# A change to a kernel

A Trainium2 kernel in Tile for eight cores. Each change is traced through the code before it is run; then its result is given, and at the end why.

## The inputs

From the reference program:

~~~python
kernel_name = 'mk_prb_d1_jaxref_r8_7e4c6c'
~~~

The reference program's inputs, by name, type and shape, before any split over the cores:

~~~text
L0_attn_hidden_states: bfloat16 [4, 1024, 128]
L0_attn_Wq: bfloat16 [1024, 128]
L0_attn_Wk: bfloat16 [1024, 128]
L0_attn_Wv: bfloat16 [1024, 128]
L0_attn_Wa: bfloat16 [16, 128]
L0_attn_ba: bfloat16 [16]
L0_attn_Wb: bfloat16 [16, 128]
L0_attn_bb: bfloat16 [16]
L0_attn_conv_q_w: bfloat16 [1024, 1, 4]
L0_attn_conv_q_b: bfloat16 [1024]
L0_attn_conv_k_w: bfloat16 [1024, 1, 4]
L0_attn_conv_k_b: bfloat16 [1024]
L0_attn_conv_v_w: bfloat16 [1024, 1, 4]
L0_attn_conv_v_b: bfloat16 [1024]
L0_attn_Wg: bfloat16 [1024, 128]
L0_attn_bg: bfloat16 [1024]
L0_attn_Wo: bfloat16 [128, 1024]
L0_ffn_gate_w: bfloat16 [128, 8]
L0_ffn_gate_b: bfloat16 [8]
L0_ffn_w1: bfloat16 [8, 128, 512]
L0_ffn_b1: bfloat16 [8, 512]
L0_ffn_w2: bfloat16 [8, 512, 128]
L0_ffn_b2: bfloat16 [8, 128]
~~~

## The kernel

This version passes the check below.

~~~python
from concourse import mybir
import concourse.bass as bass
from concourse.kernels.custom_comms.mesh import tile_mesh_allgather_device
F32 = mybir.dt.float32
BF = mybir.dt.bfloat16
ALU = mybir.AluOpType
ACTF = mybir.ActivationFunctionType
AX = mybir.AxisListType
GROUP = [list(range(8))]
NEG = -30000.0
def input_shard_spec():
    b = ("core_a", "core_b")
    spec = {"L0_attn_hidden_states": (b, None, None), "L0_attn_Wo": (None, "hbm")}
    for n in ("Wq", "Wk", "Wv", "Wa", "Wb", "Wg"):
        spec["L0_attn_" + n] = ("hbm", None)
    for n in ("conv_q_w", "conv_k_w", "conv_v_w"):
        spec["L0_attn_" + n] = ("hbm", None, None)
    for n in ("conv_q_b", "conv_k_b", "conv_v_b", "bg", "ba", "bb"):
        spec["L0_attn_" + n] = ("hbm",)
    spec["L0_ffn_w1"] = ("hbm", None, None)
    spec["L0_ffn_w2"] = ("hbm", None, None)
    spec["L0_ffn_b1"] = ("hbm", None)
    spec["L0_ffn_b2"] = ("hbm", None)
    return spec
def bc(ap, shape):
    return ap.to_broadcast(shape)
def kernel(tc, ins, outs):
    nc = tc.nc
    A = {k[8:]: v for k, v in ins.items() if k.startswith("L0_attn_")}
    M = {k[7:]: v for k, v in ins.items() if k.startswith("L0_ffn_")}
    out = outs[0]
    NT = 8
    pid = nc.vector.partition_id()
    import contextlib
    st = contextlib.ExitStack()
    with st:
        P = lambda name, bufs=1: st.enter_context(tc.sbuf_pool(name=name, bufs=bufs))
        cst = P("cst")
        per = P("per")
        wk = P("wk", 2)
        w1p = P("w1p", 1)
        dr = st.enter_context(tc.tile_pool(name="dr", bufs=1, space=bass.MemoryType.DRAM))
        ps = st.enter_context(tc.psum_pool(name="ps", bufs=1))
        NB = {"n": 3, "s": 3, "g": 2}
        def psum(shape, dt=F32, tag="g"):
            return ps.tile(shape, dt, name="ps_" + tag, tag=tag, bufs=NB[tag])
        V, S, G, T = nc.vector, nc.scalar, nc.gpsimd, nc.tensor
        x = per.tile([128, NT, 128], BF, name="x")
        nc.sync.dma_start(out=x[:], in_=A["hidden_states"][0].rearrange("(n p) d -> p n d", p=128))
        wrawt = per.tile([128, 4, 4, 128], BF, name="wrawt", tag="wraw")
        wraw = {}
        cw = {}
        for n in ("k", "v", "q"):
            cw[n] = per.tile([128, 4, 4], BF, name="cw" + n)
            (nc.scalar if n == "k" else nc.gpsimd).dma_start(out=cw[n][:], in_=A[f"conv_{n}_w"].rearrange("(t p) o k -> p t (o k)", p=128))
        for n in ("k", "v", "q", "g"):
            wraw[n] = wrawt[:, "kvqg".index(n)]
            eng = nc.sync if n in "vg" else nc.scalar
            eng.dma_start(out=wraw[n], in_=A["W" + n].rearrange("(t p) d -> p t d", p=128))
        ones = cst.tile([128, 512], BF, name="ones")
        V.memset(ones[:], 1.0)
        ident = cst.tile([128, 128], BF, name="ident")
        G.affine_select(ident[:], ones[:, 0:128], pattern=[[-1, 128]], compare_op=ALU.is_equal, fill=0.0, base=0, channel_multiplier=1)
        wab = per.tile([16, 128], BF, name="wab")
        nc.sync.dma_start(out=wab[0:8, :], in_=A["Wa"][:, :])
        nc.sync.dma_start(out=wab[8:16, :], in_=A["Wb"][:, :])
        bab = per.tile([1, 16], BF, name="bab")
        nc.sync.dma_start(out=bab[:, 0:8], in_=A["ba"][None, :])
        nc.sync.dma_start(out=bab[:, 8:16], in_=A["bb"][None, :])
        brow = per.tile([128, 2, 512], BF, name="brow")
        G.memset(brow[:], 0.0)
        nc.scalar.dma_start(out=brow[0:1, 0, :], in_=A["conv_k_b"][None, :])
        nc.scalar.dma_start(out=brow[0:1, 1, :], in_=A["conv_v_b"][None, :])
        gw = per.tile([128, 8], BF, name="gw")
        nc.sync.dma_start(out=gw[:], in_=M["gate_w"][:, :])
        gb = per.tile([1, 8], BF, name="gb")
        nc.sync.dma_start(out=gb[:], in_=M["gate_b"][None, :])
        wo = per.tile([128, 4, 128], BF, name="wo")
        nc.sync.dma_start(out=wo[:], in_=A["Wo"].rearrange("d (t c) -> d t c", c=128))
        bcol_b = per.tile([128, 2, 4], BF, name="bcol_b")
        nc.gpsimd.dma_start(out=bcol_b[:, 0, :], in_=A["conv_q_b"].rearrange("(t p) -> p t", p=128))
        nc.gpsimd.dma_start(out=bcol_b[:, 1, :], in_=A["bg"].rearrange("(t p) -> p t", p=128))
        mb1b = per.tile([128, 4, 4], BF, name="mb1b")
        nc.gpsimd.dma_start(out=mb1b[:], in_=M["b1"].rearrange("e (f p) -> p e f", p=128))
        mb2 = per.tile([4, 128], BF, name="mb2")
        nc.sync.dma_start(out=mb2[:], in_=M["b2"][:, :])
        mw = per.tile([128, 2, 2048], BF, name="mw", tag="mw")
        mw1 = mw[:, 0].rearrange("p (e f) -> p e f", e=4)
        mw2 = mw[:, 1].rearrange("p (e f d) -> p e f d", e=4, f=4)
        nc.sync.dma_start(out=mw1, in_=M["w1"].rearrange("e d f -> d e f"))
        nc.sync.dma_start(out=mw2, in_=M["w2"].rearrange("e (f p) d -> p e f d", p=128))
        blk = cst.tile([128, 128], BF, name="blk")
        G.memset(blk[:], 0.0)
        G.memset(blk[0:64, 0:64], 1.0)
        G.memset(blk[64:128, 64:128], 1.0)
        tri = cst.tile([128, 128], BF, name="tri")
        G.affine_select(tri[:], blk[:], pattern=[[1, 128]], compare_op=ALU.is_ge, fill=0.0, base=0, channel_multiplier=-1)
        strl = cst.tile([128, 128], BF, name="strl")
        G.affine_select(strl[:], blk[:], pattern=[[-1, 128]], compare_op=ALU.is_gt, fill=0.0, base=0, channel_multiplier=1)
        negm = cst.tile([128, 512], BF, name="negm")
        for i in range(4):
            G.tensor_scalar(negm[:, i * 128:(i + 1) * 128], tri[:], -NEG, NEG, ALU.mult, ALU.add)
        act = {"cls": None, "prev": [], "cur": []}
        def tab(cls, bi):
            if act["cls"] != cls:
                act["prev"], act["cur"], act["cls"] = act["cur"], [], cls
            for p in act["prev"]:
                tc.add_manual_dep(bi.ins, p.ins.name, mybir.DependencyInfo(mybir.DependencyClass.NoSync, mybir.DependencyReason.DATA), reason="act table phase")
            act["cur"].append(bi)
            return bi
        def rsqrt(dst, src, shape, nm):
            y = wk.tile(shape, F32, name="rs_y" + nm, bufs=1)
            t = wk.tile(shape, F32, name="rs_t" + nm, bufs=1)
            V.tensor_scalar(y[:].bitcast(mybir.dt.int32), src.bitcast(mybir.dt.int32), -0.5, 1597463007.0, ALU.mult, ALU.add)
            for it in range(3):
                V.tensor_tensor(t[:], y[:], y[:], ALU.mult)
                V.tensor_tensor(t[:], t[:], src, ALU.mult)
                V.tensor_scalar(t[:], t[:], -0.5, 1.5, ALU.mult, ALU.add)
                V.tensor_tensor(dst if it == 2 else y[:], y[:], t[:], ALU.mult)
        stats = wk.tile([128, NT, 6], F32, name="stats")
        mv = per.tile([128, NT, 2], F32, name="mv")
        for n in range(NT):
            V.bn_stats(stats[:, n, :], x[:, n, :])
            V.bn_aggr(mv[:, n, :], stats[:, n, :])
        rstd = per.tile([128, NT], F32, name="rstd")
        vpe = wk.tile([128, NT], F32, name="vpe")
        V.tensor_scalar(vpe[:], mv[:, :, 1], 1e-5, None, ALU.add)
        rsqrt(rstd[:], vpe[:], [128, NT], "l")
        xn = per.tile([128, NT, 128], BF, name="xn", tag="xn")
        xnT = per.tile([128, 3 + 1024], BF, name="xnT")
        V.memset(xnT[:, 0:3], 0.0)
        xT = per.tile([128, 1024], BF, name="xT", tag="xn")
        for hf in range(2):
            pt = psum([128, 4, 128], BF, "s")
            for n4 in range(4):
                n = hf * 4 + n4
                V.tensor_scalar(xn[:, n, :], x[:, n, :], mv[:, n, 0:1], rstd[:, n:n + 1], ALU.subtract, ALU.mult)
                T.transpose(pt[:, n4, :], xn[:, n, :], ident[:])
            V.tensor_copy(xnT[:, 3 + hf * 512:3 + hf * 512 + 512], pt[:].rearrange("p a b -> p (a b)"))
        wabT = per.tile([128, 16], BF, name="wabT")
        pt = psum([128, 16], BF, "g")
        T.transpose(pt[:], wab[:], ident[0:16, 0:16])
        V.tensor_copy(wabT[:], pt[:])
        pz = psum([128, NT, 16], F32, "g")
        for n in range(NT):
            T.matmul(pz[:, n, :], lhsT=xnT[:, 3 + n * 128:3 + (n + 1) * 128], rhs=wabT[:], start=(n == 0), stop=False, skip_group_check=True)
            T.matmul(pz[:, n, :], lhsT=ones[0:1, 0:128], rhs=bab[:], start=False, stop=True, skip_group_check=True)
        sp = per.tile([128, NT, 16], F32, name="sp")
        z = wk.tile([128, NT, 16], F32, name="z")
        V.tensor_scalar(z[:], pz[:], -1.0, None, ALU.mult)
        az = wk.tile([128, NT, 16], F32, name="az")
        S.activation(az[:], z[:], ACTF.Abs)
        tab("e0", S.activation(az[:], az[:], ACTF.Exp, scale=-1.0))
        tab("l0", S.activation(az[:], az[:], ACTF.Ln, bias=1.0))
        V.tensor_scalar(z[:], z[:], 0.0, None, ALU.max)
        V.tensor_tensor(sp[:], z[:], az[:], ALU.add)
        la = per.tile([128, NT, 8], BF, name="la")
        V.tensor_scalar(la[:], sp[:, :, 0:8], -1.0, None, ALU.mult)
        WTt = per.tile([128, 3, 4, 4, 128], BF, name="WTt", tag="wtt")
        WT = {}
        k_ = 0
        for n in ("k", "v", "q"):
            WT[n] = WTt[:, "kvq".index(n)]
            for ct in range(4):
                dg = wk.tile([128, 4, 128], BF, name="dg", tag="GB", bufs=4)
                (V if n != "q" else G).tensor_tensor(dg[:], bc(ident[:, None, :], [128, 4, 128]), bc(cw[n][:, ct, :, None], [128, 4, 128]), ALU.mult)
                pw = psum([128, 4, 128], F32, "n")
                T.matmul(pw[:], lhsT=wraw[n][:, ct, :], rhs=dg[:], start=True, stop=True)
                if n == "v" and ct % 2:
                    V.tensor_copy(WT[n][:, :, ct, :], pw[:])
                else:
                    S.copy(WT[n][:, :, ct, :], pw[:])
                k_ += 1
        bcol = per.tile([128, 2, 4], F32, name="bcol")
        G.tensor_copy(bcol[:], bcol_b[:])
        mb1 = per.tile([128, 4, 4], F32, name="mb1")
        G.tensor_copy(mb1[:], mb1b[:])
        pg = psum([128, 2, 64], F32, "g")
        T.matmul(pg[:, 0, :], lhsT=tri[:], rhs=la[:].rearrange("p n h -> p (n h)"), start=True, stop=True)
        T.matmul(pg[:, 1, :], lhsT=strl[:], rhs=la[:].rearrange("p n h -> p (n h)"), start=True, stop=True)
        gam = per.tile([128, 2, NT, 8], F32, name="gam")
        tab("e1", S.activation(gam[:].rearrange("p a n h -> p a (n h)"), pg[:], ACTF.Exp))
        sqb = per.tile([128, NT, 8], F32, name="sqb")
        tab("e1", S.activation(sqb[:], sp[:, :, 8:16], ACTF.Exp, scale=-0.5))
        Kr = per.tile([128, NT, 512], BF, name="Kr")
        Vr = per.tile([128, NT, 512], BF, name="Vr")
        KQT = per.tile([128, 2, 4, 1024], BF, name="KQT")
        GT = per.tile([128, 4, 1024], BF, name="GT", tag="gt")
        yg = GT
        Krv = Kr[:].rearrange("p n (h d) -> p n h d", h=8)
        Vrv = Vr[:].rearrange("p n (h d) -> p n h d", h=8)
        ss = per.tile([128, NT, 8], F32, name="ss")
        rho = per.tile([128, NT, 8], F32, name="rho")
        xy = per.tile([128, 2, NT, 8], F32, name="xy")
        NH = 4
        Hbs = [per.tile([128, 4, 128], BF, name=f"Hb{i}") for i in range(NH)]
        Tec = per.tile([128, 32, 64], BF, name="Tec")
        TTec = per.tile([128, 32, 64], BF, name="TTec")
        TTe = per.tile([128, 32, 128], BF, name="TTe", tag="tte")
        Xf = [per.tile([128, 8, 128], BF, name=f"Xf{i}") for i in range(2)]
        X2f = [per.tile([128, 8, 128], BF, name=f"X2f{i}") for i in range(2)]
        TT2f = [per.tile([128, 8, 128], BF, name=f"TT2f{i}") for i in range(3)]
        AIT = per.tile([128, 32, 128], BF, name="AIT")
        PTs = [per.tile([128, 32, 128], BF, name="PT0", tag="pt0"), None]
        Es, GBs, tl, W2 = {}, {}, {}, {}
        def proj_kv(n):
            for j, w in enumerate(("k", "v")):
                pk = psum([128, 512], F32, "n")
                for k in range(4):
                    T.matmul(pk[:], lhsT=xnT[:, n * 128 + k:n * 128 + k + 128], rhs=WT[w][:, k, :, :], start=(k == 0), stop=False)
                T.matmul(pk[:], lhsT=ones[:, 0:128], rhs=brow[:, j, :], start=False, stop=True)
                tab("s0", S.activation((Kr, Vr)[j][:, n, :], pk[:], ACTF.Silu))
                if j == 0:
                    ksq = wk.tile([128, 512], BF, name="ksq")
                    G.tensor_tensor(ksq[:], Kr[:, n], Kr[:, n], ALU.mult)
                    V.tensor_reduce(ss[:, n], ksq[:].rearrange("p (h d) -> p h d", h=8), AX.X, ALU.add)
                yield
        def proj_q(hf):
            for ct in range(4):
                pq = psum([128, 512], F32, "n")
                for k in range(4):
                    T.matmul(pq[:], lhsT=WT["q"][:, k, ct, :], rhs=xnT[:, hf * 512 + k:hf * 512 + k + 512], start=(k == 0), stop=(k == 3))
                tab("s0", S.activation(KQT[:, 1, ct, hf * 512:hf * 512 + 512], pq[:], ACTF.Silu, bias=bcol[:, 0, ct:ct + 1]))
                yield
        def proj_g():
            for ct in range(4):
                for hf in range(2):
                    pq = psum([128, 512], F32, "n")
                    T.matmul(pq[:], lhsT=WgT[:, ct, :], rhs=xnT[:, 3 + hf * 512:3 + hf * 512 + 512], start=True, stop=True)
                    tab("s0", S.activation(GT[:, ct, hf * 512:hf * 512 + 512], pq[:], ACTF.Silu, bias=bcol[:, 1, ct:ct + 1]))
                    yield
        def rhos(n):
            V.tensor_scalar(ss[:, n], ss[:, n], 1e-24, None, ALU.max)
            rsqrt(rho[:, n], ss[:, n], [128, 8], "k")
            V.tensor_tensor(rho[:, n], rho[:, n], sqb[:, n], ALU.mult)
            scale(V, Krv[:, n], Krv[:, n], rho[:, n])
            scale(V, Vrv[:, n], Vrv[:, n], sqb[:, n])
            yield
        def scale(eng, dst, src, sc):
            eng.tensor_tensor(dst, src, bc(sc[:, :, None], [128, 8, 64]), ALU.mult)
        def sumsq(which, n, sq):
            pq = psum([128, 8, 64], F32, "g")
            for h in range(8):
                T.matmul(pq[:, h, :], lhsT=Es[n][:, h, :], rhs=sq[:, h, :], start=(h == 0), stop=True, skip_group_check=True)
            V.tensor_reduce(xy[:, which, n, :], pq[:], AX.X, ALU.max)
        def prepE(n, cls):
            le = wk.tile([128, 8, 128], BF, name="le", bufs=2)
            (V if n in (1, 3) else G).tensor_tensor(le[:], bc(tri[:, None, :], [128, 8, 128]), bc(la[:, n, :, None], [128, 8, 128]), ALU.mult)
            if n < 6:
                E = wk.tile([128, 8, 128], BF, name="E", bufs=5)
            else:
                E = wtb[:, 32 + (n - 6) * 8:40 + (n - 6) * 8, :]
            Es[n] = E
            for i in range(2):
                pe = psum([128, 512], F32, "g")
                T.matmul(pe[:], lhsT=strl[:], rhs=le[:, i * 4:i * 4 + 4, :], start=True, stop=False)
                T.matmul(pe[:], lhsT=ident[:], rhs=negm[:], start=False, stop=True)
                tab(cls, S.activation(E[:, i * 4:i * 4 + 4, :].rearrange("p a b -> p (a b)"), pe[:], ACTF.Exp))
            yield
            lx = wk.tile([128, 8, 64], BF, name="lx", bufs=1)
            G.tensor_copy(lx[:], bc(la[:, n, :, None], [128, 8, 64]))
            pb = psum([128, 4, 128], F32, "g")
            for hp in range(4):
                T.matmul(pb[:, hp, :], lhsT=lx[:, 2 * hp:2 * hp + 2, :].rearrange("p r d -> p (r d)"), rhs=tri[:], start=True, stop=True)
            GBs[n] = wk.tile([128, 4, 128], BF, name="GB", tag="GB", bufs=4)
            tab(cls, S.activation(GBs[n][:], pb[:], ACTF.Exp))
            yield
        def prepK(n, tg):
            t0 = n * 128
            g0 = (n % 4) * 8
            E, PT = Es[n], PTs[n // 4]
            pt = psum([128, 4, 128], BF, tg)
            for hp in range(4):
                T.transpose(pt[:, hp, :], Kr[:, n, hp * 128:hp * 128 + 128], ident[:])
            S.copy(KQT[:, 0, :, t0:t0 + 128], pt[:])
            yield
            for j, dst in enumerate((AIT, PT)):
                for par in range(2):
                    rows = slice(par * 64, par * 64 + 64)
                    pm = psum([128, 4, 128], F32, tg)
                    for hp in range(4):
                        T.matmul(pm[:, hp, :], lhsT=KQT[rows, 0, hp, t0:t0 + 128], rhs=KQT[rows, j, hp, t0:t0 + 128], start=True, stop=True)
                    V.tensor_tensor(dst[:, g0 + par:g0 + 8:2, :], pm[:], E[:, par:8:2, :], ALU.mult)
                    yield
                if j == 0:
                    G.affine_select(AIT[:, g0:g0 + 8, :], AIT[:, g0:g0 + 8, :], pattern=[[0, 8], [-1, 128]], compare_op=ALU.not_equal, fill=1.0, base=0, channel_multiplier=1)
        def prepL(n):
            t0 = n * 128
            ksq = wk.tile([128, 8, 64], BF, name="ksq")
            V.tensor_tensor(ksq[:], Krv[:, n], Krv[:, n], ALU.mult)
            sumsq(1, n, ksq)
            yield
            KG = wk.tile([128, 8, 64], BF, name="KG", bufs=4)
            Kt = wk.tile([128, 8, 64], BF, name="Kt", bufs=4)
            tl[n] = (KG, Kt)
            scale(G, KG[:], Krv[:, n], gam[:, 0, n])
            scale(G, Kt[:], Krv[:, n], gam[:, 1, n])
            V.tensor_tensor(KQT[:, 0, :, t0:t0 + 128], KQT[:, 1, :, t0:t0 + 128], GBs[n][:], ALU.mult)
            yield
        def t16(b):
            cpt = wk.tile([128, 32, 32], BF, name="cpt", tag="cT", bufs=1)
            for q in range(4):
                r = slice(q * 32, q * 32 + 32)
                V.tensor_copy(cpt[r, :, :], AIT[r, :, q * 32:q * 32 + 32])
            yield
            Ad = wk.tile([128, 33, 32], BF, name="Ad", tag="AT", bufs=1)
            V.transpose(Ad[:, 0:32, :], cpt[:].rearrange("p g t -> p t g"))
            yield
            Td = wk.tile([128, 33, 32], BF, name="Td", bufs=1)
            Tf = Td[:].rearrange("p a b -> p (a b)")
            G.memset(Td[:], 0.0)
            G.memset(Tf[:, 0:1024:33], 1.0)
            def diag16(t):
                return t[:].rearrange("p a b -> p (a b)").rearrange("p (b x) -> p b x", b=2)[:, :, 0:512].rearrange("p b (t s) -> p b t s", s=32)
            Tv, Av = diag16(Td), diag16(Ad)
            for r in range(15):
                m, w = 15 - r, r + 1
                tmp = wk.tile([128, 2, 15, 16], BF, name="tmp", bufs=2)
                V.tensor_tensor(tmp[:, :, 0:m, 0:w], bc(Av[:, :, r + 1:16, r:r + 1], [128, 2, m, w]), bc(Tv[:, :, r:r + 1, 0:w], [128, 2, m, w]), ALU.mult)
                V.tensor_tensor(Tv[:, :, r + 1:16, 0:w], Tv[:, :, r + 1:16, 0:w], tmp[:, :, 0:m, 0:w], ALU.subtract)
                if r % 2:
                    yield
            Tc = wk.tile([128, 32, 32], BF, name="Tc", tag="cT", bufs=1)
            TTc = wk.tile([128, 32, 32], BF, name="TTc", tag="AT", bufs=1)
            V.transpose(Tc[:].rearrange("p g s -> p s g"), Td[:, 0:32, :].rearrange("p t s -> p s t"))
            yield
            V.transpose(TTc[:].rearrange("p g t -> p t g"), Td[:, 0:32, :])
            yield
            for q in range(4):
                r = slice(q * 32, q * 32 + 32)
                cc_ = (q % 2) * 32
                V.tensor_copy(Tec[r, :, cc_:cc_ + 32], Tc[r, :, :])
                (S.copy if q % 2 else G.tensor_copy)(TTe[r, :, q * 32:q * 32 + 32], TTc[r, :, :])
            for q in range(4):
                r = slice(q * 32, q * 32 + 32)
                cc_ = (q % 2) * 32
                (S.copy if q % 2 else G.tensor_copy)(TTec[r, :, cc_:cc_ + 32], TTc[r, :, :])
            yield
        def newton(n):
            KG = tl[n][0]
            g0 = (n % 4) * 8
            Xc = wk.tile([128, 8, 64], BF, name="Xc", bufs=2)
            T1 = wk.tile([128, 8, 64], BF, name="T1c", bufs=2)
            TT1 = wk.tile([128, 8, 64], BF, name="TT1c", bufs=2)
            X, X2, TT2 = Xf[n % 2], X2f[n % 2], TT2f[n % 3]
            def mm(lhs, rhs):
                pp = psum([128, 8, 64], F32, "n")
                for g in range(8):
                    T.matmul(pp[:, g, :], lhsT=lhs[:, g, :], rhs=rhs[:, g, :], start=True, stop=True)
                return pp
            i2 = bc(ident2[:, None, :], [128, 8, 64])
            a, tec, ttec, tte = AIT[:, g0:g0 + 8], Tec[:, g0:g0 + 8], TTec[:, g0:g0 + 8], TTe[:, g0:g0 + 8]
            lo, hi = slice(0, 64), slice(64, 128)
            pp = mm(a, tec)
            V.tensor_tensor(Xc[:], i2, pp[:], ALU.subtract)
            yield
            for q in (lo, hi):
                G.tensor_copy(X[q, :, q], Xc[q])
            pp = mm(tte, Xc)
            S.copy(T1[:], pp[:])
            yield
            pp = mm(a, T1)
            for q in (lo, hi):
                V.tensor_tensor(X2[q, :, q], bc(ident2[q, None, :], [64, 8, 64]), pp[q], ALU.subtract)
            pp = mm(X, ttec)
            S.copy(TT1[:], pp[:])
            yield
            pp = mm(X2, TT1)
            for q in (lo, hi):
                S.copy(TT2[q, :, q], pp[q])
            yield
            pw = psum([128, 4, 128], F32, "n")
            for par in range(2):
                for hp in range(4):
                    T.matmul(pw[par * 64:par * 64 + 64, hp, :], lhsT=KG[:, 2 * hp + par, :], rhs=TT2[:, 2 * hp + par, :], start=(hp == 0), stop=True, skip_group_check=True)
            WKT = wk.tile([128, 4, 128], BF, name="WKT", bufs=4)
            S.activation(WKT[:], pw[:], ACTF.Copy, scale=-1.0)
            W2[n] = (WKT, TT2)
            yield
        def pair(ap):
            return ap.rearrange("p (h r) d -> p h (r d)", r=2)
        def scan(n):
            WKT, TT2 = W2[n]
            Kt, GB, PT = tl[n][1], GBs[n], PTs[n // 4]
            g0 = (n % 4) * 8
            t0 = n * 128
            U = wk.tile([128, 8, 64], BF, name="U", bufs=2)
            pu = psum([128, 8, 64], F32, "s")
            for h in range(8):
                T.matmul(pu[:, h, :], lhsT=TT2[:, h, :], rhs=Vrv[:, n, h, :], start=(h == 0), stop=False, skip_group_check=True)
            po = None
            first = True
            for cp in range(2):
                c = 2 * n + cp
                H0, H1 = Hbs[c % NH], Hbs[(c + 1) % NH]
                rows = slice(cp * 64, cp * 64 + 64)
                if c < 15:
                    dgm = wk.tile([128, 4, 128], BF, name="dgm", bufs=3)
                    G.tensor_tensor(dgm[:], bc(ident[:, None, :], [128, 4, 128]), bc(GB[:, :, cp * 64 + 63:cp * 64 + 64], [128, 4, 128]), ALU.mult)
                for hp in range(4):
                    T.matmul(pair(pu[rows])[:, hp, :], lhsT=WKT[:, hp, cp * 64:cp * 64 + 64], rhs=H0[:, hp, :], start=False, stop=True, skip_group_check=True)
                V.tensor_copy(U[rows, 0:4, :], pu[rows, 0:4, :])
                S.copy(U[rows, 4:8, :], pu[rows, 4:8, :])
                yield
                if c < 15:
                    ph = psum([128, 4, 128], F32, "s")
                    for hp in range(4):
                        T.matmul(ph[:, hp, :], lhsT=dgm[:, hp, :], rhs=H0[:, hp, :], start=(hp == 0), stop=False, skip_group_check=True)
                    for hp in range(4):
                        T.matmul(ph[:, hp, :], lhsT=pair(Kt[rows])[:, hp], rhs=pair(U[rows])[:, hp], start=False, stop=True, skip_group_check=True)
                    V.tensor_copy(H1[0:64, :, 0:64], ph[0:64, :, 0:64])
                    S.copy(H1[64:128, :, 64:128], ph[64:128, :, 64:128])
                if po is None:
                    po = psum([128, 4, 128], F32, "s")
                for hp in range(4):
                    T.matmul(po[:, hp, cp * 64:cp * 64 + 64], lhsT=H0[:, hp, :], rhs=KQT[:, 0, hp, t0 + cp * 64:t0 + cp * 64 + 64], start=first, stop=False, skip_group_check=True)
                    first = False
                yield
            usq = wk.tile([128, 8, 64], BF, name="usq", bufs=1)
            S.activation(usq[:], pu[:], ACTF.Square)
            for hp in range(4):
                for par in range(2):
                    T.matmul(po[par * 64:par * 64 + 64, hp, :], lhsT=U[:, 2 * hp + par, :], rhs=PT[:, g0 + 2 * hp + par, :], start=False, stop=True, skip_group_check=True)
            V.tensor_tensor(yg[:, :, t0:t0 + 128], po[:], GT[:, :, t0:t0 + 128], ALU.mult)
            sumsq(0, n, usq)
            yield
        def sequential():
            for ct in range(4):
                for hf in range(2):
                    pq = psum([128, 512], F32, "g")
                    T.matmul(pq[:], lhsT=WgT[:, ct, :], rhs=xnT[:, 3 + hf * 512:3 + hf * 512 + 512], start=True, stop=True)
                    S.activation(GT[:, ct, hf * 512:hf * 512 + 512], pq[:], ACTF.Silu, bias=bcol[:, 1, ct:ct + 1])
            qd = dr.tile([1024, 512], BF, name="qd")
            kd = dr.tile([1024, 512], BF, name="kd")
            ad = dr.tile([1024, 8], F32, name="ad")
            aa = wk.tile([128, NT, 8], F32, name="aa", tag="sxy", bufs=1)
            S.activation(aa[:], sp[:, :, 0:8], ACTF.Exp, scale=-1.0)
            nc.sync.dma_start(out=ad[:, :].rearrange("(n p) h -> p n h", p=128), in_=aa[:])
            VT = KQT[:, 0]
            for n in range(NT):
                pt = psum([128, 4, 128], BF, "g")
                for hp in range(4):
                    T.transpose(pt[:, hp, :], KQT[:, 1, hp, n * 128:n * 128 + 128], ident[:])
                qs = wk.tile([128, 512], BF, name="qs", tag="ksq")
                V.tensor_copy(qs[:], pt[:].rearrange("p a b -> p (a b)"))
                nc.sync.dma_start(out=qd[n * 128:n * 128 + 128, :], in_=qs[:])
                nc.sync.dma_start(out=kd[n * 128:n * 128 + 128, :], in_=Kr[:, n, :])
                pt = psum([128, 4, 128], BF, "g")
                for hp in range(4):
                    T.transpose(pt[:, hp, :], Vr[:, n, hp * 128:hp * 128 + 128], ident[:])
                V.tensor_copy(VT[:, :, n * 128:n * 128 + 128], pt[:])
            f1 = wk.tile([128, 2, 4, 64], F32, name="f1", tag="T1", bufs=1)
            st_, w = f1[:, 0], f1[:, 1]
            V.memset(f1[:], 0.0)
            with tc.For_i(0, 1024, 1) as t:
                kq = wk.tile([128, 2, 4, 64], BF, name="kq", tag="ksq")
                ab = wk.tile([128, 4], F32, name="ab", tag="ab", bufs=1)
                uu = wk.tile([128, 3, 4], F32, name="uu", tag="uu", bufs=1)
                for par in range(2):
                    r = slice(par * 64, par * 64 + 64)
                    for j, d in enumerate((kd, qd)):
                        nc.sync.dma_start(out=kq[r, j], in_=bc(d[bass.ds(t, 1), :].rearrange("o (h r d) -> o r h d", r=2, d=64)[:, par], [64, 4, 64]))
                    nc.sync.dma_start(out=ab[r, :], in_=bc(ad[bass.ds(t, 1), :].rearrange("o (h r) -> o r h", r=2)[:, par], [64, 4]))
                V.tensor_tensor(w, st_, kq[:, 0], ALU.mult)
                V.tensor_reduce(uu[:, 0], w, AX.X, ALU.add)
                V.tensor_tensor(uu[:, 0], uu[:, 0], ab[:], ALU.mult)
                V.tensor_tensor(uu[:, 1], VT[:, :, bass.ds(t, 1)].rearrange("p h o -> p (h o)"), uu[:, 0], ALU.subtract)
                V.tensor_tensor(st_, st_, bc(ab[:, :, None], [128, 4, 64]), ALU.mult)
                V.tensor_tensor(w, kq[:, 0], bc(uu[:, 1, :, None], [128, 4, 64]), ALU.mult)
                V.tensor_tensor(st_, st_, w, ALU.add)
                V.tensor_scalar(st_, st_, -5.0, 5.0, ALU.max, ALU.min)
                V.tensor_tensor(w, st_, kq[:, 1], ALU.mult)
                V.tensor_reduce(uu[:, 2], w, AX.X, ALU.add)
                V.tensor_tensor(yg[:, :, bass.ds(t, 1)], uu[:, 2, :, None], GT[:, :, bass.ds(t, 1)], ALU.mult)
        def drive(*gs):
            gs = [g if isinstance(g, tuple) else (g, 1) for g in gs]
            while gs:
                keep_ = []
                for g, k in gs:
                    alive = True
                    for _ in range(k):
                        if next(g, g) is g:
                            alive = False
                            break
                    if alive:
                        keep_.append((g, k))
                gs = keep_
        def chain(*gs):
            for g in gs:
                yield from (g() if callable(g) else g)
        def call(f, *a):
            f(*a)
            yield
        drive(chain(*[prepE(n, "e1") for n in range(4)]))
        ident2 = cst.tile([128, 64], F32, name="ident2")
        for q in (0, 64):
            G.tensor_scalar(ident2[q:q + 64, :], ident[q:q + 64, q:q + 64], 2.0, None, ALU.mult)
        utri = cst.tile([128, 128], BF, name="utri")
        G.affine_select(utri[:], ones[:, 0:128], pattern=[[1, 128]], compare_op=ALU.is_ge, fill=0.0, base=0, channel_multiplier=-1)
        srow = cst.tile([128, 2, 128], F32, name="srow")
        for i in range(2):
            G.affine_select(srow[:, i, :], ones[:, 0:128], pattern=[[0, 128]], compare_op=ALU.is_equal, fill=0.0, base=-(i * 64 + 63), channel_multiplier=1)
        ctab = cst.tile([128, 8, 10], F32, name="ctab")
        G.memset(ctab[:], 0.0)
        for b in range(1, 4):
            for r in range(0, 2 * b, 2):
                G.memset(ctab[:, 2 * b:2 * b + 2, r:r + 1], 1.0)
        for p in range(8):
            G.memset(ctab[:, p:p + 1, 8 + p % 2:9 + p % 2], 1.0)
        for i in range(NH):
            G.memset(Hbs[i][:], 0.0)
        for tz in [TTe, Tec, TTec] + Xf + X2f + TT2f:
            G.memset(tz[:].bitcast(F32), 0.0)
        kv = [proj_kv(n) for n in range(8)]
        drive(chain(kv[0], rhos(0), kv[1], proj_q(0), rhos(1)))
        drive(chain(kv[2], prepK(0, "s"), rhos(2), kv[3], prepK(1, "s"), rhos(3), prepK(2, "s"), prepK(3, "s")))
        WgT = per.tile([128, 4, 128], BF, name="WgT")
        WoT = per.tile([128, 4, 128], BF, name="WoT")
        pt = psum([128, 8, 128], BF, "g")
        for ct in range(4):
            T.transpose(pt[:, ct, :], wraw["g"][:, ct, :], ident[:])
            T.transpose(pt[:, 4 + ct, :], wo[:, ct, :], ident[:])
        V.tensor_copy(WgT[:], pt[:, 0:4, :])
        V.tensor_copy(WoT[:], pt[:, 4:8, :])
        csel = cst.tile([128, 10], F32, name="csel")
        V.tensor_copy(csel[:], ctab[:, bass.ds(pid, 1), :].rearrange("p a b -> p (a b)"))
        for hf in range(2):
            pt = psum([128, 4, 128], BF, "g")
            for n4 in range(4):
                T.transpose(pt[:, n4, :], x[:, hf * 4 + n4, :], ident[:])
            V.tensor_copy(xT[:, hf * 512:hf * 512 + 512], pt[:].rearrange("p a b -> p (a b)"))
        drive((t16(0), 2), chain(*[g for n in range(4, 8) for g in (kv[n], rhos(n))], proj_q(1), proj_g()))
        drive(chain(*[prepL(n) for n in range(1)]))
        wtb = per.tile([128, 48, 128], BF, name="wtb", tag="wtt")
        PTs[1] = wtb[:, 0:32, :]
        wl = per.tile([128, NT, 4], F32, name="wl")
        wlT = per.tile([4, NT, 128], BF, name="wlT")
        acc = per.tile([128, NT, 128], F32, name="acc", tag="wraw")
        G.tensor_scalar(acc[:], x[:], 0.5, None, ALU.mult)
        def moe(hf, e):
            hT = wk.tile([128, 4, 512], BF, name="hT", bufs=1)
            for f in range(4):
                pf = psum([128, 512], F32, "g")
                T.matmul(pf[:], lhsT=mw1[:, e, f * 128:(f + 1) * 128], rhs=xnT[:, 3 + hf * 512:3 + hf * 512 + 512], start=True, stop=True)
                S.activation(hT[:, f, :], pf[:], ACTF.Relu, bias=mb1[:, e, f:f + 1])
                if f == 1:
                    yield
            yield
            po = psum([128, 4, 128], F32, "g")
            for t4 in range(4):
                for f in range(4):
                    T.matmul(po[:, t4, :], lhsT=hT[:, f, t4 * 128:(t4 + 1) * 128], rhs=mw2[:, e, f, :], start=(f == 0 and t4 == 0), stop=(f == 3), skip_group_check=True)
            for t4 in range(4):
                n = hf * 4 + t4
                V.scalar_tensor_tensor(acc[:, n, :], po[:, t4, :], wl[:, n, e:e + 1], acc[:, n, :], ALU.mult, ALU.add)
            yield
        def outproj(dst, n0, nn):
            po = psum([128, 4, 128], F32, "g")
            first = True
            for t4 in range(nn):
                n = n0 + t4
                T.matmul(po[:, t4, :], lhsT=wlT[:, n, :], rhs=mb2[:], start=first, stop=False, skip_group_check=True)
                first = False
                for hp in range(4):
                    T.matmul(po[:, t4, :], lhsT=yg[:, hp, n * 128:(n + 1) * 128], rhs=WoT[:, hp, :], start=False, stop=(hp == 3), skip_group_check=True)
            V.tensor_tensor(dst, po[:, 0:nn, :], acc[:, n0:n0 + nn, :], ALU.add)
        def exchange(part, every):
            tile_mesh_allgather_device(tc, every[:], part[:].rearrange("p n d -> p (n d)"), "R p f -> S p R f", replica_groups=GROUP)
        def finish(every, n0, nn):
            ev = every[:].rearrange("p (b h) (n d) -> p b h n d", h=2, d=128)
            for b in range(0, 4, 2):
                V.tensor_tensor(res[:, b:b + 2, n0:n0 + nn], ev[:, b:b + 2, 0], ev[:, b:b + 2, 1], ALU.add)
                for b_ in (b, b + 1):
                    (nc.sync, nc.scalar)[b_ % 2].dma_start(out=out[b_, n0 * 128:(n0 + nn) * 128].rearrange("(n p) d -> p n d", p=128), in_=res[:, b_, n0:n0 + nn])
        drive(newton(0))
        drive(chain(*[prepL(n) for n in range(1, 2)]))
        def routing():
            plg = psum([128, NT, 8], F32, "g")
            for n in range(NT):
                T.matmul(plg[:, n, :], lhsT=xT[:, n * 128:(n + 1) * 128], rhs=gw[:], start=(n == 0), stop=True, skip_group_check=True)
            pcs = psum([128, 2, 8], F32, "g")
            T.matmul(pcs[:, 0, :], lhsT=ones[:, 0:128], rhs=gw[:], start=True, stop=True, skip_group_check=True)
            T.matmul(pcs[:, 1, :], lhsT=ones[0:1, 0:128], rhs=gb[:], start=False, stop=True, skip_group_check=True)
            csb = wk.tile([128, 2, 8], F32, name="csb")
            V.tensor_copy(csb[:], pcs[:])
            lg = per.tile([128, NT, 8], F32, name="lg")
            t8 = wk.tile([128, NT, 8], F32, name="t8")
            V.tensor_tensor(t8[:], bc(mv[:, :, 0:1], [128, NT, 8]), bc(csb[:, 0:1, :], [128, NT, 8]), ALU.mult)
            V.tensor_tensor(lg[:], plg[:], t8[:], ALU.subtract)
            V.tensor_tensor(lg[:], lg[:], bc(rstd[:, :, None], [128, NT, 8]), ALU.mult)
            V.tensor_tensor(lg[:], lg[:], bc(csb[:, 1:2, :], [128, NT, 8]), ALU.add)
            mx = per.tile([128, NT, 8], F32, name="mx")
            for n in range(NT):
                V.max(mx[:, n, :], lg[:, n, :])
            sel = per.tile([128, NT, 8], BF, name="sel")
            V.tensor_tensor(sel[:], lg[:], bc(mx[:, :, 1:2], [128, NT, 8]), ALU.is_ge)
            pr = psum([128, NT + 1, 8], F32, "g")
            T.matmul(pr[:, 0:NT, :], lhsT=utri[:], rhs=sel[:], start=True, stop=False, skip_group_check=True)
            for m in range(NT):
                T.matmul(pr[:, m + 1:NT + 1, :], lhsT=ones[:, 0:128], rhs=bc(sel[:, m:m + 1, :], [128, NT - m, 8]), start=False, stop=(m == NT - 1), skip_group_check=True)
            rk = per.tile([128, NT + 1, 8], F32, name="rk")
            V.tensor_copy(rk[:], pr[:])
            cnt = per.tile([128, 8], F32, name="cnt")
            V.tensor_copy(cnt[:], rk[:, NT, :])
            call = per.tile([128, 8, 8], F32, name="call")
            tile_mesh_allgather_device(tc, call[:], cnt[:], "R p f -> S p R f", replica_groups=GROUP)
            pre = wk.tile([128, 8, 8], F32, name="pre")
            V.tensor_tensor(pre[:], call[:], bc(csel[:, 0:8, None], [128, 8, 8]), ALU.mult)
            pfx = wk.tile([128, 8], F32, name="pfx")
            V.tensor_reduce(pfx[:], pre[:].rearrange("p r e -> p e r"), AX.X, ALU.add)
            V.tensor_tensor(rk[:, 0:NT, :], rk[:, 0:NT, :], bc(pfx[:, None, :], [128, NT, 8]), ALU.add)
            keep = wk.tile([128, NT, 8], F32, name="keep")
            V.tensor_scalar(keep[:], rk[:, 0:NT, :], 640.0, None, ALU.is_le)
            V.tensor_tensor(keep[:], keep[:], sel[:], ALU.mult)
            ex = wk.tile([128, NT, 8], F32, name="ex")
            V.tensor_tensor(ex[:], lg[:], bc(mx[:, :, 0:1], [128, NT, 8]), ALU.subtract)
            tab("e2", S.activation(ex[:], ex[:], ACTF.Exp))
            den = wk.tile([128, NT], F32, name="den")
            V.tensor_tensor(den[:], mx[:, :, 1], mx[:, :, 0], ALU.subtract)
            tab("e2", S.activation(den[:], den[:], ACTF.Exp))
            V.tensor_scalar(den[:], den[:], 1.0, None, ALU.add)
            V.reciprocal(den[:], den[:])
            V.tensor_tensor(ex[:], ex[:], keep[:], ALU.mult)
            V.tensor_tensor(ex[:], ex[:], bc(den[:, :, None], [128, NT, 8]), ALU.mult)
            wl2 = wk.tile([128, NT, 4], F32, name="wl2")
            V.tensor_scalar(wl[:], ex[:, :, 0:4], csel[:, 8:9], None, ALU.mult)
            V.tensor_scalar(wl2[:], ex[:, :, 4:8], csel[:, 9:10], None, ALU.mult)
            V.tensor_tensor(wl[:], wl[:], wl2[:], ALU.add)
            wlb = per.tile([128, NT, 4], BF, name="wlb")
            V.tensor_copy(wlb[:], wl[:])
            pt = psum([4, NT, 128], BF, "g")
            for n in range(NT):
                T.transpose(pt[:, n, :], wlb[:, n, :], ident[:])
            V.tensor_copy(wlT[:], pt[:])
            yield
        drive(chain(*[(lambda n=n: scan(n)) for n in range(4)]),
              (chain(*[g for n in range(1, 4) for g in ((lambda n=n: newton(n)), (lambda n=n: prepL(n + 1) if n < 3 else iter(())), prepE(n + 3, "e2"))], prepE(7, "e2"),
                     *[prepK(n, "g") for n in range(4, 8)], t16(1)), 3),
              chain(routing(), *[moe(0, e) for e in range(4)]))
        drive(chain(*[prepL(n) for n in range(4, 8)]))
        drive((lambda: newton(4))())
        part0 = per.tile([128, 4, 128], BF, name="part0")
        part1 = per.tile([128, 3, 128], BF, name="part1")
        part2 = per.tile([128, 1, 128], BF, name="part2")
        ev0 = per.tile([128, 8, 512], BF, name="ev0", tag="pt0")
        evx = per.tile([128, 4096], BF, name="evx", tag="tte")
        ev1 = evx[:, 0:3072].rearrange("p (r f) -> p r f", r=8)
        ev2 = evx[:, 3072:4096].rearrange("p (r f) -> p r f", r=8)
        def send(part, ev, n0, nn):
            outproj(part[:], n0, nn)
            exchange(part, ev)
        def recv(ev, n0, nn):
            finish(ev, n0, nn)
        def early():
            send(part0, ev0, 0, 4)
            yield
        drive(chain(*[(lambda n=n: scan(n)) for n in range(4, 7)]),
              (chain(*[(lambda n=n: newton(n)) for n in range(5, 8)]), 1),
              chain(early(), *[moe(1, e) for e in range(4)]))
        res = per.tile([128, 4, NT, 128], BF, name="res", tag="mw")
        drive((lambda: scan(7))(), call(send, part1, ev1, 4, 3), call(recv, ev0, 0, 4))
        send(part2, ev2, 7, 1)
        recv(ev1, 4, 3)
        recv(ev2, 7, 1)
        pse = psum([128, 2, 128], F32, "g")
        pga = psum([128, 2, 64], F32, "g")
        for i in range(2):
            T.matmul(pga[:, i, :], lhsT=srow[:, i, :], rhs=gam[:, 0].rearrange("p n h -> p (n h)"), start=(i == 0), stop=True, skip_group_check=True)
            T.matmul(pse[:, i, :], lhsT=srow[:, i, :], rhs=xy[:].rearrange("p a n h -> p (a n h)"), start=(i == 0), stop=True, skip_group_check=True)
        gend = wk.tile([128, 2, 8, 17], F32, name="gend", bufs=1)
        xend = wk.tile([128, 2, 8, 17], F32, name="xend", bufs=1)
        car = wk.tile([128, 2, 8, 17], F32, name="car", bufs=1)
        V.memset(gend[:, :, :, 0:1], 0.0)
        V.memset(xend[:, :, :, 0:1], 0.0)
        for i in range(2):
            for a in range(2):
                V.tensor_copy(gend[:, a, :, 1 + i:17:2], pga[:, i, :].rearrange("p (n h) -> p h n", h=8))
                V.tensor_copy(xend[:, a, :, 1 + i:17:2], pse[:, i, a * 64:a * 64 + 64].rearrange("p (n h) -> p h n", h=8))
        V.tensor_tensor_scan(car[:].rearrange("p a h c -> p (a h c)"), gend[:].rearrange("p a h c -> p (a h c)"), xend[:].rearrange("p a h c -> p (a h c)"), 0.0, ALU.mult, ALU.add)
        sxy = wk.tile([128, 2, NT, 8], F32, name="sxy", bufs=1)
        for i in range(2):
            r = slice(i * 64, i * 64 + 64)
            for a in range(2):
                V.tensor_tensor(sxy[r, a], car[r, a, :, i:16:2].rearrange("p h n -> p n h"), gam[r, 0], ALU.mult)
        V.tensor_tensor(sxy[:], sxy[:], xy[:], ALU.add)
        okt = wk.tile([128, NT * 8], F32, name="okt", bufs=1)
        V.tensor_tensor(okt[:], sxy[:, 0].rearrange("p n h -> p (n h)"), sxy[:, 1].rearrange("p n h -> p (n h)"), ALU.mult)
        V.tensor_scalar(okt[:], okt[:], 4.95 * 4.95, None, ALU.is_le)
        okm = per.tile([128, 8], BF, name="okm", bufs=1)
        V.tensor_reduce(okm[:], okt[:].rearrange("p (n h) -> p h n", h=8), AX.X, ALU.min)
        okall = per.tile([128, 8, 8], BF, name="okall")
        tile_mesh_allgather_device(tc, okall[:], okm[:], "R p f -> S p R f", replica_groups=GROUP)
        okc = wk.tile([1, 1], F32, name="okc", bufs=1)
        pok = psum([1, 64], F32, "g")
        T.matmul(pok[:], lhsT=ones[:, 0:1], rhs=okall[:].rearrange("p a b -> p (a b)"), start=True, stop=True)
        V.tensor_reduce(okc[:], pok[:], AX.X, ALU.add)
        oki = wk.tile([1, 1], mybir.dt.int32, name="oki", bufs=1)
        V.tensor_copy(oki[:], okc[:])
        nok = nc.values_load(oki[0:1, 0:1], min_val=0, max_val=8192)
        with tc.If(nok < 8192):
            sequential()
            for a_ in ((part0, ev0, 0, 4), (part1, ev1, 4, 3), (part2, ev2, 7, 1)):
                send(*a_)
                recv(*a_[1:])
~~~

## The check

Each version is built for the chip and then run in the instruction-level simulator with its race detector on. The run must end, and the outputs must be finite and agree with the reference within bounds. A version can fail by a data race, a semaphore race, a deadlock, NaN or inf, wrong values, a read of memory that it has not written, or a refusal by the build. The simulator fills memory that was never written with NaN and refuses most reads of bytes that still belong to an earlier tile. Tile gives a tile its slot at its first write; tiles of one tag take their slots in the order in which the code first writes them, while other ready work may be reordered; a deadlock over slots is found when the kernel is built.

## Change 1, to the kernel above

~~~diff
--- before.py
+++ after.py
@@ -108,6 +108,11 @@
                 tc.add_manual_dep(bi.ins, p.ins.name, mybir.DependencyInfo(mybir.DependencyClass.NoSync, mybir.DependencyReason.DATA), reason="act table phase")
             act["cur"].append(bi)
             return bi
+        gates = {}
+        def gate(key, bi):
+            if key in gates:
+                tc.add_manual_dep(bi.ins, gates[key].ins.name, mybir.DependencyInfo(mybir.DependencyClass.NoSync, mybir.DependencyReason.DATA), reason="order on one engine")
+            return bi
         def rsqrt(dst, src, shape, nm):
             y = wk.tile(shape, F32, name="rs_y" + nm, bufs=1)
             t = wk.tile(shape, F32, name="rs_t" + nm, bufs=1)
@@ -163,7 +168,7 @@
             WT[n] = WTt[:, "kvq".index(n)]
             for ct in range(4):
                 dg = wk.tile([128, 4, 128], BF, name="dg", tag="GB", bufs=4)
-                (V if n != "q" else G).tensor_tensor(dg[:], bc(ident[:, None, :], [128, 4, 128]), bc(cw[n][:, ct, :, None], [128, 4, 128]), ALU.mult)
+                V.tensor_tensor(dg[:], bc(ident[:, None, :], [128, 4, 128]), bc(cw[n][:, ct, :, None], [128, 4, 128]), ALU.mult)
                 pw = psum([128, 4, 128], F32, "n")
                 T.matmul(pw[:], lhsT=wraw[n][:, ct, :], rhs=dg[:], start=True, stop=True)
                 if n == "v" and ct % 2:
@@ -212,8 +217,13 @@
                 tab("s0", S.activation((Kr, Vr)[j][:, n, :], pk[:], ACTF.Silu))
                 if j == 0:
                     ksq = wk.tile([128, 512], BF, name="ksq")
-                    G.tensor_tensor(ksq[:], Kr[:, n], Kr[:, n], ALU.mult)
-                    V.tensor_reduce(ss[:, n], ksq[:].rearrange("p (h d) -> p h d", h=8), AX.X, ALU.add)
+                    if n < 4:
+                        S.activation(ksq[:], Kr[:, n], ACTF.Square)
+                    else:
+                        G.tensor_tensor(ksq[:], Kr[:, n], Kr[:, n], ALU.mult)
+                    red = V.tensor_reduce(ss[:, n], ksq[:].rearrange("p (h d) -> p h d", h=8), AX.X, ALU.add)
+                    if n >= 4:
+                        gate("t0", red)
                 yield
         def proj_q(hf):
             for ct in range(4):
@@ -234,10 +244,9 @@
             rsqrt(rho[:, n], ss[:, n], [128, 8], "k")
             V.tensor_tensor(rho[:, n], rho[:, n], sqb[:, n], ALU.mult)
             scale(V, Krv[:, n], Krv[:, n], rho[:, n])
-            scale(V, Vrv[:, n], Vrv[:, n], sqb[:, n])
             yield
         def scale(eng, dst, src, sc):
-            eng.tensor_tensor(dst, src, bc(sc[:, :, None], [128, 8, 64]), ALU.mult)
+            return eng.tensor_tensor(dst, src, bc(sc[:, :, None], [128, 8, 64]), ALU.mult)
         def sumsq(which, n, sq):
             pq = psum([128, 8, 64], F32, "g")
             for h in range(8):
@@ -287,15 +296,16 @@
         def prepL(n):
             t0 = n * 128
             ksq = wk.tile([128, 8, 64], BF, name="ksq")
-            V.tensor_tensor(ksq[:], Krv[:, n], Krv[:, n], ALU.mult)
+            gate(("t0", "t1")[n // 4], V.tensor_tensor(ksq[:], Krv[:, n], Krv[:, n], ALU.mult))
             sumsq(1, n, ksq)
             yield
             KG = wk.tile([128, 8, 64], BF, name="KG", bufs=4)
             Kt = wk.tile([128, 8, 64], BF, name="Kt", bufs=4)
             tl[n] = (KG, Kt)
             scale(G, KG[:], Krv[:, n], gam[:, 0, n])
+            gate(("t0", "t1")[n // 4], scale(V, Vrv[:, n], Vrv[:, n], sqb[:, n]))
             scale(G, Kt[:], Krv[:, n], gam[:, 1, n])
-            V.tensor_tensor(KQT[:, 0, :, t0:t0 + 128], KQT[:, 1, :, t0:t0 + 128], GBs[n][:], ALU.mult)
+            gate(("t0", "t1")[n // 4], V.tensor_tensor(KQT[:, 0, :, t0:t0 + 128], KQT[:, 1, :, t0:t0 + 128], GBs[n][:], ALU.mult))
             yield
         def t16(b):
             cpt = wk.tile([128, 32, 32], BF, name="cpt", tag="cT", bufs=1)
@@ -329,7 +339,7 @@
             for q in range(4):
                 r = slice(q * 32, q * 32 + 32)
                 cc_ = (q % 2) * 32
-                V.tensor_copy(Tec[r, :, cc_:cc_ + 32], Tc[r, :, :])
+                gates[f"t{b}"] = V.tensor_copy(Tec[r, :, cc_:cc_ + 32], Tc[r, :, :])
                 (S.copy if q % 2 else G.tensor_copy)(TTe[r, :, q * 32:q * 32 + 32], TTc[r, :, :])
             for q in range(4):
                 r = slice(q * 32, q * 32 + 32)
@@ -510,7 +520,7 @@
         for i in range(NH):
             G.memset(Hbs[i][:], 0.0)
         for tz in [TTe, Tec, TTec] + Xf + X2f + TT2f:
-            G.memset(tz[:].bitcast(F32), 0.0)
+            V.memset(tz[:].bitcast(F32), 0.0)
         kv = [proj_kv(n) for n in range(8)]
         drive(chain(kv[0], rhos(0), kv[1], proj_q(0), rhos(1)))
         drive(chain(kv[2], prepK(0, "s"), rhos(2), kv[3], prepK(1, "s"), rhos(3), prepK(2, "s"), prepK(3, "s")))
@@ -529,14 +539,15 @@
             for n4 in range(4):
                 T.transpose(pt[:, n4, :], x[:, hf * 4 + n4, :], ident[:])
             V.tensor_copy(xT[:, hf * 512:hf * 512 + 512], pt[:].rearrange("p a b -> p (a b)"))
-        drive((t16(0), 2), chain(*[g for n in range(4, 8) for g in (kv[n], rhos(n))], proj_q(1), proj_g()))
+        drive(t16(0))
+        drive(chain(*[g for n in range(4, 8) for g in (kv[n], rhos(n))], proj_q(1), proj_g()))
         drive(chain(*[prepL(n) for n in range(1)]))
         wtb = per.tile([128, 48, 128], BF, name="wtb", tag="wtt")
         PTs[1] = wtb[:, 0:32, :]
         wl = per.tile([128, NT, 4], F32, name="wl")
         wlT = per.tile([4, NT, 128], BF, name="wlT")
         acc = per.tile([128, NT, 128], F32, name="acc", tag="wraw")
-        G.tensor_scalar(acc[:], x[:], 0.5, None, ALU.mult)
+        gate("t0", V.tensor_scalar(acc[:], x[:], 0.5, None, ALU.mult))
         def moe(hf, e):
             hT = wk.tile([128, 4, 512], BF, name="hT", bufs=1)
             for f in range(4):
@@ -582,10 +593,10 @@
             T.matmul(pcs[:, 0, :], lhsT=ones[:, 0:128], rhs=gw[:], start=True, stop=True, skip_group_check=True)
             T.matmul(pcs[:, 1, :], lhsT=ones[0:1, 0:128], rhs=gb[:], start=False, stop=True, skip_group_check=True)
             csb = wk.tile([128, 2, 8], F32, name="csb")
-            V.tensor_copy(csb[:], pcs[:])
+            gate("t0", V.tensor_copy(csb[:], pcs[:]))
             lg = per.tile([128, NT, 8], F32, name="lg")
             t8 = wk.tile([128, NT, 8], F32, name="t8")
-            V.tensor_tensor(t8[:], bc(mv[:, :, 0:1], [128, NT, 8]), bc(csb[:, 0:1, :], [128, NT, 8]), ALU.mult)
+            gate("t0", V.tensor_tensor(t8[:], bc(mv[:, :, 0:1], [128, NT, 8]), bc(csb[:, 0:1, :], [128, NT, 8]), ALU.mult))
             V.tensor_tensor(lg[:], plg[:], t8[:], ALU.subtract)
             V.tensor_tensor(lg[:], lg[:], bc(rstd[:, :, None], [128, NT, 8]), ALU.mult)
             V.tensor_tensor(lg[:], lg[:], bc(csb[:, 1:2, :], [128, NT, 8]), ALU.add)
@@ -634,9 +645,11 @@
             V.tensor_copy(wlT[:], pt[:])
             yield
         drive(chain(*[(lambda n=n: scan(n)) for n in range(4)]),
-              (chain(*[g for n in range(1, 4) for g in ((lambda n=n: newton(n)), (lambda n=n: prepL(n + 1) if n < 3 else iter(())), prepE(n + 3, "e2"))], prepE(7, "e2"),
-                     *[prepK(n, "g") for n in range(4, 8)], t16(1)), 3),
-              chain(routing(), *[moe(0, e) for e in range(4)]))
+              (chain(*[g for n in range(1, 4) for g in ((lambda n=n: newton(n)), (lambda n=n: prepL(n + 1) if n < 3 else iter(())))], *[prepE(n, "e2") for n in range(4, 8)],
+                     *[prepK(n, "g") for n in range(4, 8)], t16(1)), 4),
+              (routing(), 1))
+        drive(*[moe(0, e) for e in range(2)])
+        drive(*[moe(0, e) for e in range(2, 4)])
         drive(chain(*[prepL(n) for n in range(4, 8)]))
         drive((lambda: newton(4))())
         part0 = per.tile([128, 4, 128], BF, name="part0")
~~~

### Trace

1. The diff in order:
- `gates`/`gate`: adds a NoSync edge to a recorded instruction.
- `dg` for "q" moves from `G` to `V`; tag "GB".
- `proj_kv`: for n < 4 `ksq` comes from `S.activation(... Square)`; for n >= 4 the reduce is gated on "t0".
- `rhos` loses the `Vrv` scale; `scale` returns its instruction; `prepL` gains that scale on `V`, with gates.
- `t16` records `gates[f"t{b}"]` at its `Tec` copies.
- The memsets of `TTe, Tec, TTec, Xf, X2f, TT2f` move to `V`.
- `t16(0)` is driven alone, before `proj_kv(4..7)`.
- `acc` moves to `V`, gated; two routing instructions are gated.
- The middle drive: `prepE(4..7)` come after `newton(3)`, 4 steps a round; `moe` leaves it.
- `moe(0, 0)` and `moe(0, 1)` are driven side by side, then 2 and 3: tag "hT" (one buffer), PSUM tag "g" (two buffers).

2. Could a gate point at something later? `gates["t0"]` is set in `t16(0)`, now driven to its end before the `kv[4]` reduce, `prepL(0)`, `acc` and routing. `gates["t1"]` is set in `t16(1)`, and `prepL(4..7)` come after that drive. `t16(0)` uses `AIT` from `prepK(0..3)` and none of the gated results. All edges point backwards in the code, so by themselves they make no cycle.

3. Operands on the new engines: `dg`, `acc` and the bitcast memsets are SBUF to SBUF on VectorE, with equal start partitions for `ident`/`cw`. `ACTF.Square` reads `Kr` and writes bf16 in SBUF. Nothing here touches PSUM from a wrong engine.

4. Is `Vr` scaled before each reader? `scan(n)` reads `Vrv[:, n, h, :]`. `prepL(0)` and `prepL(1)` precede the middle drive. There `prepL(2)` is at calls 7 to 8 of its chain, about round 2, and `prepL(3)` at 15 to 16, round 4; `scan(2)` starts near round 11. `prepL(4..7)` precede the scans of 4 to 7. Each n is scaled once, and `sequential` reads `Vr` after all of them. `Krv` is still scaled in `rhos`. That closes.

5. The reordered `prepE` and its tags. A newton has 6 yields and a prepL 2, so calls 1 to 22 finish `newton(3)`; `prepE(4)` takes 23 and 24, `prepE(7)` 29 and 30, rounds 6 to 8. Tag "GB" has 4 slots: GB4 needs GB0, read by `dgm` in `scan(0)`, rounds 1 to 5; GB6 needs GB2, read in `scan(2)`, rounds 11 to 15.

6. Question: does `pb` of `prepE(6)` and `prepE(7)` hold both "g" slots while the scans need "g"? GB6 is freed by the second `dgm` of `scan(2)`. Reaching that needs `scan(1)`'s states and "s" tiles. `usq` of n=1 needs only `sumsq(0, 0)`, coded in round 5, so `pu` of n=1 is released. Then `pb` of 6 drains, one "g" slot turns over through the `prepK` tiles to `sumsq(0, 1)` in round 10, and `scan(2)`, `scan(3)` follow to free GB3. No cycle shows here. Tag E has 5 slots: E5 needs E0, last read by `sumsq(0, 0)`. Closed.

7. Now `drive(*[moe(0, e) for e in range(2)])`. `drive` takes one `next` per generator per round. Trip 1, `moe(0, 0)`: `hT = wk.tile([128, 4, 512], BF, name="hT", bufs=1)`, call it hT0; f=0 and f=1 each take a `psum([128, 512], F32, "g")`, run the matmul, and `S.activation(hT[:, f, :], pf[:], ACTF.Relu, ...)`; then `if f == 1: yield`.

8. Same round, `moe(0, 1)`: a second tile, hT1, on the one slot. Its f=0 and f=1 matmuls fill two more "g" tiles, pf(1,0) and pf(1,1). Their activations would be the first writes of hT1.

9. Trip 2, `moe(0, 0)` again: f=2 and f=3 take "g" tiles pf(0,2) and pf(0,3), and write hT0. Trip 3: `po` takes a "g" tile and the matmuls read `lhsT=hT[:, f, ...]` of hT0. Only then is hT0 finished.

10. Question: can hT1 obtain its slot? Only when hT0 is released, and a release waits for all accessors of hT0, among them the f=2, f=3 activations and the 16 `po` matmuls. Those need pf(0,2), pf(0,3) and `po` in "g".

11. Can pf(0,2) obtain a "g" slot? `NB` gives "g" 2. Tiles of one tag are first written in code order: pf(0,0), pf(0,1), pf(1,0), pf(1,1), pf(0,2). After the first two drain into hT0, pf(1,0) and pf(1,1) occupy both slots. Each is released by its activation, which writes hT1, which waits for hT0. pf(0,2) cannot overtake them in the tag.

12. The cycle is hT1's first write → release of hT0 → activation f=2 of `moe(0, 0)` → slot for pf(0,2) → release of pf(1,0) or pf(1,1) → the write of hT1. Reordering other work does not help: every edge is a slot count, a data edge or the code order of a tag's first writes. In the passing code `chain(routing(), *[moe(0, e) ...])` finished one `moe` before the next began, so hT0 had no accessor after hT1's first write.

13. The second drive, e = 2 and 3, repeats the pattern. `moe(1, e)` stays in a chain and does not.

14. Forecast: the engine moves, the gates, the `Vr` scale and the `prepE` order close. The interleaved `moe` pair forms a slot cycle on every schedule, to be found when the kernel is built, before any value is computed. A deadlock is expected.

Verdict before the run: it deadlocks (chance of passing: 3 in 100).

### Result

The version deadlocked.

~~~text
concourse.bass_interp.DeadlockException: Deadlock detected!
Tile hT_2092 (needed by I-2095, InstActivation from kernel.py::556) is waiting for a slot of tag 'hT' (without tag= or offset=, a tile's tag is its name) of pool 'wk' (bufs=1); all of that tag's slots are held by hT_2085.
Tile ps_g_2099 (needed by I-2100, InstMatmult from kernel.py::555) is waiting for a slot of tag 'g' of pool 'ps' (bufs=2); all of that tag's slots are held by ps_g_2093, ps_g_2096.
Tile ksq_2257 (needed by I-2258, InstTensorTensor from kernel.py::299) is waiting for a slot of tag 'ksq' (without tag= or offset=, a tile's tag is its name) of pool 'wk' (bufs=2); all of that tag's slots are held by ksq_2221, ksq_2239.
Tile usq_2735 (needed by I-2736, InstActivation from kernel.py::430) is waiting for a slot of tag 'usq' (without tag= or offset=, a tile's tag is its name) of pool 'wk' (bufs=1); all of that tag's slots are held by usq_2542.
Tile ps_s_3016 (needed by I-3017, InstMatmult from kernel.py::418) is waiting for a slot of tag 's' of pool 'ps' (bufs=3); all of that tag's slots are held by ps_s_2582, ps_s_2789, ps_s_2970.
If the tiles on a line above must be live at the same time, raise bufs= for their tag or give some of them another tag.
Core 0, ins I-2101, InstActivation from kernel.py::556 deadlocked waiting for instruction I-2100, InstMatmult from kernel.py::555 to complete in instruction I-2101
Core 0, ins I-2103, InstMatmult from kernel.py::555 deadlocked waiting for instruction I-2100, InstMatmult from kernel.py::555 to start in instruction I-2103
Core 0, ins I-2104, InstActivation from kernel.py::556 deadlocked waiting for instruction I-2103, InstMatmult from kernel.py::555 to complete in instruction I-2104
Core 0, ins I-2106, InstMatmult from kernel.py::555 deadlocked waiting for instruction I-2103, InstMatmult from kernel.py::555 to start in instruction I-2106
Core 0, ins I-2110, InstActivation from kernel.py::556 deadlocked waiting for instruction I-2106, 
~~~

## Trying a fix

Step 12 found this cycle. hT_2085 is hT0, hT_2092 is hT1 with first write I-2095; ps_g_2093 and ps_g_2096 are pf(1,0) and pf(1,1), and ps_g_2099, of I-2100, is pf(0,2). Both pairs (step 13) need `chain`, which adds no buffer.

~~~diff
--- before.py
+++ after.py
@@ -649,6 +649,5 @@
                      *[prepK(n, "g") for n in range(4, 8)], t16(1)), 4),
               (routing(), 1))
-        drive(*[moe(0, e) for e in range(2)])
-        drive(*[moe(0, e) for e in range(2, 4)])
+        drive(chain(*[moe(0, e) for e in range(4)]))
         drive(chain(*[prepL(n) for n in range(4, 8)]))
         drive((lambda: newton(4))())
~~~

Each `moe` now codes its f=2, f=3 and `po` work before the next `hT` is written, so hT0 can be released without any tile of a later `moe`. No buffer is added, so the space total stays. The ksq, usq and ps_s lines belong to later code and likely follow from the cycle. The remaining risk is a fault hidden behind it, in the new `prepE` order or the gates; steps 2, 4 and 6 hold, which makes a pass likely. Chance of passing: 90 in 100.

The patched version passed the check.

The pass bears out the cause: with the `moe` generators in a chain, the build finds no deadlock, so none of the message's waits is left without an end. The patched version was not run on a chip. It cures the fault and gives up the side-by-side drive of both pairs. "Both pairs (step 13) need `chain`" is too strong: a second `hT` buffer would break this cycle too, if SBUF has room, which no run tried. No run tested the second pair alone.

## Why change 1 failed

The deciding rule has two parts. By the check's statement, tiles of one tag take their slots in the code order of their first writes. A slot is freed only after all accessors of its tile, as step 10 says; the message shows the slots still held. Before the change, `chain` finished each `moe` before the next one allocated, so no `hT` was waited for while its own work stood behind a later tile in "g". The patched line restores that order.

On a chip. The build stops while the instructions are being ordered, so no program exists and nothing reaches a chip.

The trace in hindsight. The forecast of the deadlock was right, and steps 10 to 12 decided it.

Step 5 is false in "A newton has 6 yields": the code has 5. So `newton(3)` ends at call 19, not 22; `prepE(4)` takes calls 20 and 21 and `prepE(7)` takes 26 and 27, which puts the four in rounds 5 to 7, not 6 to 8. Step 4's "calls 7 to 8" and "15 to 16" become 6 to 7 and 13 to 14; the rounds it gives, 2 and 4, stand.

The patched version keeps the gates, the engine moves, the `Vr` scale in `prepL` and the `prepE` order, so the doubts of steps 2 to 6 are settled for this check.

To carry over. When generators that ran in a chain are driven side by side, write out the first writes of the tiles of each tag in code order. Check whether a tile held across a `yield`, in a tag with fewer buffers than the generators together hold, can be freed while the other generators hold every slot of a second tag.
